# A change to a kernel

A Trainium2 kernel in raw Bass for eight cores. Each change is traced through the code before it is run; then its result is given, and at the end why.

## The inputs

From the reference program:

~~~python
kernel_name = 'mk_sandwich_d2_jaxref_1024_851b07'
~~~

The reference program's inputs, by name, type and shape, before any split over the cores:

~~~text
L0_attn_x: float32 [16, 2048, 1024]
L0_attn_wq_w: float32 [1024, 1024]
L0_attn_wq_b: float32 [1024]
L0_attn_wk_w: float32 [1024, 1024]
L0_attn_wk_b: float32 [1024]
L0_attn_wv_w: float32 [1024, 1024]
L0_attn_wv_b: float32 [1024]
L0_attn_wo_w: float32 [1024, 1024]
L0_attn_wo_b: float32 [1024]
L0_ffn_W_r: float32 [1024, 1024]
L0_ffn_W_k: float32 [1024, 1024]
L0_ffn_W_v: float32 [1024, 1024]
L0_ffn_mu_r: float32 [1024]
L0_ffn_mu_k: float32 [1024]
L1_attn_Wqkv: float32 [3072, 1024]
L1_attn_Wout: float32 [1024, 1024]
L1_ffn_w_gate: int32 [3072, 1024]
L1_ffn_w_up: int32 [3072, 1024]
L1_ffn_w_down: int32 [1024, 3072]
~~~

## The kernel

This version passes the check below. Parts that the changes do not touch are left out, as marked.

~~~python
import numpy as np
import ml_dtypes
from contextlib import ExitStack
import concourse.bass as bass
import concourse.mybir as mybir
from concourse.bass_utils import run_bass_kernel_spmd
F32 = mybir.dt.float32
BF16 = mybir.dt.bfloat16
I32 = mybir.dt.int32
ALU = mybir.AluOpType
AF = mybir.ActivationFunctionType
AX = mybir.AxisListType.X
NCORES = 8
D = 1024
SEQLEN = 2048
TOK = 4096
STRIPE = 512
NSTRIPE = TOK // STRIPE
TPS = 4
NCH = D // 128
H = 16
DH = 64
BS = 256
HID = 3072
EPS = 1e-5
class Sems:
    def __init__(self, nc, stack, tag):
        self.nc, self.stack, self.tag = nc, stack, tag
    def new(self, name):
        return self.stack.enter_context(self.nc.semaphore(f"{self.tag}_{name}"))
class Map:
    def __init__(self, nc, offset, end):
        self.nc, self.at, self.end = nc, offset, end
    def __call__(self, name, shape, dtype):
        size = shape[1] * (4 if dtype == F32 else 2)
        t = self.nc.alloc_sbuf_tensor_at(name, shape, dtype, offset=self.at)
        self.at += -(-size // 32) * 32
        assert self.at <= self.end, (name, self.at, self.end)
        return t[:]
class Stream:
    NXL, NXN, NXT = 2, 4, 2
    def __init__(self, nc, stack, sb):
        def new(name):
            return stack.enter_context(nc.semaphore(name))
        self.s_xl = [new(f"x_loaded{i}") for i in range(self.NXL)]
        self.s_xt = [new(f"x_again{i}") for i in range(self.NXT)]
        self.s_st = [new(f"stored{i}") for i in range(self.NXT)]
        self.s_mvi, self.s_lni = new("in_mean_var"), new("in_params")
        self.s_xn, self.s_T = new("xn"), new("dma_transposed")
        self.s_mvo, self.s_lno = new("out_mean_var"), new("out_params")
        self.s_ap = new("out_added")
        self.s_ident = new("ident_loaded")
        self.s_end = {e: new(f"end_{e}") for e in ("pe", "act", "dve", "pool", "sp")}
        self.ident = sb("c_ident", [128, 128], BF16)
        self.xl = [sb(f"c_xl{i}", [128, D], F32) for i in range(self.NXL)]
        self.xn = [sb(f"c_xn{i}", [128, D], BF16) for i in range(self.NXN)]
        self.xt = [sb(f"c_xt{i}", [128, D], F32) for i in range(self.NXT)]
        self.sti = sb("c_sti", [128, 48], F32)
        self.mvi = sb("c_mvi", [128, 8], F32)
        self.rsi = sb("c_rsi", [128, 4], F32)
        self.nbi = sb("c_nbi", [128, 4], F32)
        self.sto = sb("c_sto", [128, 48], F32)
        self.mvo = sb("c_mvo", [128, 8], F32)
        self.rso = sb("c_rso", [128, 4], F32)
        self.nbo = sb("c_nbo", [128, 4], F32)
        self.ve = sb("c_ve", [128, 1], F32)
        self.mhalf = sb("c_mhalf", [128, 1], F32)
    def wait_ended(self, e, me, k):
        for name in ("pe", "act", "dve", "pool", "sp"):
            if name != me:
                e.wait_ge(self.s_end[name], k)
    def leave(self, e, me):
        e.drain().then_inc(self.s_end[me], 1)
class Flow:
    def __init__(self, nc, stack, tag, st, cd, x_in, x_out, k, eps_out=EPS):
        self.tag, self.cd, self.k, self.st = tag, cd, k, st
        self.x_in, self.x_out, self.eps_out = x_in, x_out, eps_out
        self.N0 = 4 * NSTRIPE * k
        self.ident = st.ident
        self.sems = Sems(nc, stack, tag)
        self.s_T, self.s_lno, self.s_ap = st.s_T, st.s_lno, st.s_ap
        self.nbo, self.rso = st.nbo, st.rso
        self.next = None
    def in_pass(self, n):
        return n < 4 * NSTRIPE or self.next is not None
    def rows(self, n):
        if n >= 4 * NSTRIPE:
            n, x = n - 4 * NSTRIPE, self.x_out
        else:
            x = self.x_in
        return x[n * 128:(n + 1) * 128, :]
    def sp_x(self, e, n):
        st, g = self.st, self.N0 + n
        if g >= st.NXL:
            e.wait_ge(st.s_xn, g - st.NXL + 1)
        b = g - 4 * NSTRIPE
        if b >= 0:
            e.wait_ge(st.s_st[b % st.NXT], 16 * (b // st.NXT + 1))
        e.dma_start(st.xl[g % st.NXL], self.rows(n)).then_inc(
            st.s_xl[g % st.NXL], 16)
    def dve_stats_in(self, e, n):
        st, g = self.st, self.N0 + n
        q, x = g % 4, st.xl[g % st.NXL]
        e.wait_ge(st.s_xl[g % st.NXL], 16 * (g // st.NXL + 1))
        for hh in range(2):
            e.bn_stats(st.sti[:, q * 12 + hh * 6:q * 12 + hh * 6 + 6],
                       x[:, hh * 512:hh * 512 + 512])
        if g >= 4:
            e.wait_ge(st.s_lni, g - 3)
        e.drain()
        e.bn_aggr(st.mvi[:, 2 * q:2 * q + 2],
                  st.sti[:, q * 12:q * 12 + 12]).then_inc(st.s_mvi, 1)
    def pool_params(self, e, mv, rs, nb, q, eps):
        st = self.st
        e.tensor_scalar(st.ve, mv[:, 2 * q + 1:2 * q + 2], eps, None, ALU.add)
        e.drain()
        e.tensor_tensor(rs[:, q:q + 1], st.ve, st.mhalf, ALU.pow)
        e.drain()
        return e.tensor_scalar(nb[:, q:q + 1], mv[:, 2 * q:2 * q + 1],
                               rs[:, q:q + 1], -1.0, ALU.mult, ALU.mult)
    def pool_params_in(self, e, n):
        st, g = self.st, self.N0 + n
        e.wait_ge(st.s_mvi, g + 1)
        if g >= 4:
            e.wait_ge(st.s_xn, g - 3)
        self.pool_params(e, st.mvi, st.rsi, st.nbi, g % 4, EPS).then_inc(st.s_lni, 1)
    def act_xn(self, e, n):
        st, g = self.st, self.N0 + n
        q = g % 4
        e.wait_ge(st.s_lni, g + 1)
        if n >= 4:
            e.wait_ge(st.s_T, 16 * (self.tr_x(n - 4) + 1))
        e.activation(st.xn[g % st.NXN], st.xl[g % st.NXL], AF.Identity,
                     bias=st.nbi[:, q:q + 1],
                     scale=st.rsi[:, q:q + 1]).then_inc(st.s_xn, 1)
    def x_cols(self, n):
        if n >= 4 * NSTRIPE:
            return self.next.own_cols(n - 4 * NSTRIPE)
        return self.own_cols(n)
    def sp_tr(self, e, i, dst, src):
        if i >= 1:
            e.wait_ge(self.s_T, 16 * i)
        e.dma_start_transpose(dst, src).then_inc(self.s_T, 16)
    def sp_tr_x(self, e, n):
        st, g = self.st, self.N0 + n
        e.wait_ge(st.s_xn, g + 1)
        if n % 4 == 0:
            self.sp_wait_xnT(e, n // 4)
        self.sp_tr(e, self.tr_x(n), self.x_cols(n), st.xn[g % st.NXN])
    def sp_x_again(self, e, n):
        st, g = self.st, self.N0 + n
        r = g % st.NXT
        if g >= st.NXT:
            e.wait_ge(st.s_st[r], 16 * (g // st.NXT))
        e.dma_start(st.xt[r], self.rows(n)).then_inc(st.s_xt[r], 16)
    def dve_stats_out(self, e, n, half, src):
        q = n % 4
        e.bn_stats(self.st.sto[:, q * 12 + half * 6:q * 12 + half * 6 + 6], src)
    def dve_aggr_out(self, e, n):
        st, g = self.st, self.N0 + n
        q = g % 4
        if g >= 4:
            e.wait_ge(st.s_lno, g - 3)
        e.drain()
        e.bn_aggr(st.mvo[:, 2 * q:2 * q + 2],
                  st.sto[:, q * 12:q * 12 + 12]).then_inc(st.s_mvo, 1)
    def pool_params_out(self, e, n):
        st, g = self.st, self.N0 + n
        e.wait_ge(st.s_mvo, g + 1)
        self.pool_params(e, st.mvo, st.rso, st.nbo, g % 4,
                         self.eps_out).then_inc(st.s_lno, 1)
    def dve_add(self, e, n, halves):
        st, g = self.st, self.N0 + n
        q, xt = g % 4, st.xt[g % st.NXT]
        e.wait_ge(st.s_xt[g % st.NXT], 16 * (g // st.NXT + 1))
        e.wait_ge(st.s_lno, g + 1)
        e.tensor_scalar(xt, xt, st.nbo[:, q:q + 1], None, ALU.add)
        e.drain()
        for half in range(2):
            h = xt[:, half * 512:half * 512 + 512]
            e.scalar_tensor_tensor(h, halves[half], st.rso[:, q:q + 1], h,
                                   ALU.mult, ALU.add).then_inc(st.s_ap, 1)
    def act_norm(self, e, n):
        g, o = self.N0 + n, self.outb[n % 2]
        q = g % 4
        e.wait_ge(self.s_lno, g + 1)
        e.activation(o, o, AF.Identity, bias=self.nbo[:, q:q + 1],
                     scale=self.rso[:, q:q + 1]).then_inc(self.s_nrm, 1)
    def dve_final(self, e, n):
        st, g = self.st, self.N0 + n
        xt = st.xt[g % st.NXT]
        e.wait_ge(st.s_xt[g % st.NXT], 16 * (g // st.NXT + 1))
        e.wait_ge(self.s_nrm, n + 1)
        e.tensor_tensor(xt, xt, self.outb[n % 2], ALU.add).then_inc(st.s_ap, 2)
    def pool_store(self, e, n):
        st, g = self.st, self.N0 + n
        r = g % st.NXT
        e.wait_ge(st.s_ap, 2 * g + 2)
        e.dma_start(self.rows_out(n), st.xt[r]).then_inc(st.s_st[r], 16)
    def rows_out(self, n):
        return self.x_out[n * 128:(n + 1) * 128, :]
    @staticmethod
    def pool_load(e, sbuf, dram, cols, sem):
        e.dma_start(sbuf, dram.rearrange("(c p) h -> p c h", p=128)[:, :, cols]
                    ).then_inc(sem, 16)
class L0Attn(Flow):
    def __init__(self, nc, stack, sb, ps, st, cd, x_in, x_out, k):
        P = "p1"
        self.wq = sb(P + "_wq", [128, NCH * D], BF16)
        self.wk = sb(P + "_wk", [128, NCH * D], BF16)
        self.wv = sb(P + "_wv", [128, NCH * D], BF16)
        self.wo = sb(P + "_wo", [128, NCH * D], BF16)
        self.bq = sb(P + "_bq", [128, NCH], F32)
        self.bk = sb(P + "_bk", [128, NCH], F32)
        self.bvb = sb(P + "_bvb", [128, D], BF16)
        self.bob = sb(P + "_bob", [128, D], BF16)
        self.mask4 = sb(P + "_mask4", [128, 512], BF16)
        super().__init__(nc, stack, P, st, cd, x_in, x_out, k)
        self.xnT = sb(P + "_xnT", [128, NCH * 512], BF16)
        self.qf = sb(P + "_qf", [128, NCH * 512], BF16)
        self.kf = sb(P + "_kf", [128, TPS * D], BF16)
        self.vst = sb(P + "_vst", [128, TPS * D], BF16)
        self.ktm = sb(P + "_ktm", [128, TPS * D], BF16)
        self.sT = [sb(P + f"_sT{i}", [128, 2048], BF16) for i in range(2)]
        self.stb = [sb(P + f"_stb{i}", [128, 512], BF16) for i in range(2)]
        self.ofm = [sb(P + f"_ofm{i}", [128, D], BF16) for i in range(2)]
        self.outb = [sb(P + f"_out{i}", [128, D], F32) for i in range(2)]
        self.pj = [ps(P + f"_pj{i}", [128, 512], F32) for i in range(5)]
        self.po = [ps(P + f"_po{i}", [128, 512], F32) for i in range(2)]
        self.pst = ps(P + "_pst", [128, 512], F32)
        n = self.sems.new
        self.s_b, self.s_bb = n("bias"), [n("bias_v"), n("bias_o")]
        self.s_w = [n(f"w{i}") for i in range(8)]
        self.s_kmm, self.s_qmm, self.s_vmm = n("kmm"), n("qmm"), n("vmm")
        self.s_kf, self.s_qf, self.s_vf = n("kf"), n("qf"), n("vf")
        self.s_smm, self.s_msk = n("scores"), n("masked")
        self.s_omm, self.s_dmm = n("omm"), n("state_mm")
        self.s_scp, self.s_oev = n("state_bf16"), n("ofm")
        self.s_wmm, self.s_wf, self.s_nrm = n("wmm"), n("wf"), n("out_normed")
        self.ring = []
    def tr_k(self, s, t):
        return 4 + 8 * s + t
    def tr_x(self, n):
        return n if n < 4 else 8 * (n // 4) + n % 4
    def own_cols(self, n):
        t = n % 4
        return self.xnT.rearrange("p (c w) -> p c w", c=NCH)[
            :, :, t * 128:t * 128 + 128]
    def sp_wait_xnT(self, e, u):
        if u >= 1:
            e.wait_ge(self.s_vmm, 8 * u)
    def sp_tr_k(self, e, s, t):
        e.wait_ge(self.s_kf, 8 * s + 8)
        if s >= 1:
            e.wait_ge(self.s_dmm, 4 * s)
        self.sp_tr(e, self.tr_k(s, t),
                   self.ktm[:, t * D:(t + 1) * D].rearrange(
                       "p (c w) -> p c w", c=NCH),
                   self.kf[:, t * D:(t + 1) * D])
    def sp(self, e):
        cd = self.cd
        for t in range(2):
            self.sp_x(e, t)
        e.dma_start(self.bk, cd["l0a_bk"]).then_inc(self.s_b, 16)
        e.wait_ge(self.s_b, 16)
        e.dma_start(self.bq, cd["l0a_bq"]).then_inc(self.s_b, 16)
        e.wait_ge(self.s_b, 32)
        e.dma_start(self.mask4, cd["l0mask4"]).then_inc(self.s_b, 16)
        for t in range(TPS):
            self.sp_tr_x(e, t)
            if t < 2:
                self.sp_x(e, t + 2)
        for s in range(NSTRIPE):
            n = 4 * s
            self.sp_x(e, n + 4)
            self.sp_x(e, n + 5)
            if s >= 1:
                self.sp_x_again(e, n - 1)
            for t in range(TPS):
                self.sp_tr_k(e, s, t)
            self.sp_x(e, n + 6)
            self.sp_x(e, n + 7)
            for t in range(TPS):
                self.sp_tr_x(e, n + 4 + t)
                if t < 3:
                    self.sp_x_again(e, n + t)
        self.sp_x_again(e, 4 * NSTRIPE - 1)
    def pool_weight(self, e, i):
        w, d = ((self.wk, "l0a_wkT"), (self.wq, "l0a_wqT"),
                (self.wv, "l0a_wvT"), (self.wo, "l0a_woT"))[i // 2]
        cols = slice((i % 2) * 512, (i % 2) * 512 + 512)
        self.pool_load(e, w.rearrange("p (c h) -> p c h", c=NCH)[:, :, cols],
                       self.cd[d], cols, self.s_w[i])
    def pool(self, e):
        e.memset(self.st.mhalf, -0.5)
        self.pool_weight(e, 0)
        self.pool_weight(e, 1)
        for t in range(TPS):
            self.pool_params_in(e, t)
        for i in range(2, 6):
            self.pool_weight(e, i)
        e.dma_start(self.bvb, self.cd["l0a_bvb"]).then_inc(self.s_bb[0], 16)
        self.pool_weight(e, 6)
        self.pool_weight(e, 7)
        e.dma_start(self.bob, self.cd["l0a_bob"]).then_inc(self.s_bb[1], 16)
        for s in range(NSTRIPE):
            n = 4 * s
# ... lines 308 to 325 left out
    def take(self, e):
        g = len(self.ring)
        if g >= 5:
            sem, value = self.ring[g - 5]
            e.wait_ge(sem, value)
        return self.pj[g % 5]
    def pe_feat(self, e, s, co, w, sem, rel):
        bank = self.take(e)
        for c in range(NCH):
            ins = e.matmul(bank, w[:, c * D + co * 128:c * D + co * 128 + 128],
                           self.xnT[:, c * 512:(c + 1) * 512],
                           start=(c == 0), stop=(c == NCH - 1))
        ins.then_inc(sem, 1)
        self.ring.append((rel, 8 * s + co + 1))
    def pe_v(self, e, s, k):
        t, eh = k // 2, k % 2
        if s == 0 and k < 2:
            e.wait_ge(self.s_w[4 + eh], 16)
        bank = self.take(e)
        for c in range(NCH):
            ins = e.matmul(bank, self.xnT[:, c * 512 + t * 128:c * 512 + t * 128 + 128],
                           self.wv[:, c * D + eh * 512:c * D + eh * 512 + 512],
                           start=(c == 0), stop=(c == NCH - 1))
        ins.then_inc(self.s_vmm, 1)
        self.ring.append((self.s_vf, 8 * s + k + 1))
# ... lines 351 to 418 left out
    def pe_w(self, e, n):
        for eh in range(2):
            if n == 0:
                e.wait_ge(self.s_w[6 + eh], 16)
            bank = self.take(e)
            e.wait_ge(self.s_oev, 2 * n + 2)
            for c in range(NCH):
                ins = e.matmul(bank, self.ofm[n % 2][:, c * 128:(c + 1) * 128],
                               self.wo[:, c * D + eh * 512:c * D + eh * 512 + 512],
                               start=(c == 0), stop=(c == NCH - 1))
            ins.then_inc(self.s_wmm, 1)
            self.ring.append((self.s_wf, 2 * n + eh + 1))
# ... lines 431 to 462 left out
    def group_bank(self, s, kind, k):
        w, first = (2, 46 + 48 * (s - 1)) if s >= 1 else (0, 0)
        if kind == "k":
            g = first + k + (w if k >= 2 else 0)
        elif kind == "q":
            g = first + 8 + w + k
        elif kind == "v":
            g = first + w + (16, 16, 16, 16, 20, 20, 24, 24)[k] + k
        elif kind == "s":
            t, q = k // 4, k % 4
            g = first + w + (20, 26, 32, 38)[t] + q
        else:
            t, eh = k // 2, k % 2
            if t == 3:
                g = 46 + 48 * s + (2 if s + 1 < NSTRIPE else 0) + eh
            else:
                g = first + w + (36, 42, 44)[t] + eh
        return self.pj[g % 5]
    def act_k(self, e, s, co):
        e.wait_ge(self.s_kmm, 8 * s + co + 1)
        if s >= 1 and co == 0:
            e.wait_ge(self.s_T, 16 * (self.tr_k(s - 1, 3) + 1))
        if s == 0 and co == 0:
            e.wait_ge(self.s_b, 48)
        e.activation(
            self.kf.rearrange("p (t c w) -> p t c w", t=TPS, c=NCH)[:, :, co, :],
            self.group_bank(s, "k", co).rearrange("p (t w) -> p t w", t=TPS),
            AF.Identity, bias=self.bk[:, co:co + 1]).then_inc(self.s_kf, 1)
    def act_q(self, e, s, co):
        e.wait_ge(self.s_qmm, 8 * s + co + 1)
        e.activation(self.qf[:, co * 512:(co + 1) * 512],
                     self.group_bank(s, "q", co), AF.Identity,
                     bias=self.bq[:, co:co + 1]).then_inc(self.s_qf, 1)
    def act_state(self, e, n):
        e.wait_ge(self.s_dmm, n + 1)
        e.activation(self.stb[n % 2], self.pst, AF.Copy).then_inc(self.s_scp, 1)
    def act_o(self, e, n):
        for half in range(2):
            e.wait_ge(self.s_omm, 2 * n + half + 1)
            if n >= 2 and half == 0:
                e.wait_ge(self.s_wmm, 2 * n - 2)
            e.activation(self.ofm[n % 2][:, half * 512:half * 512 + 512],
                         self.po[half], AF.Copy).then_inc(self.s_oev, 1)
# ... lines 506 to 527 left out
    def dve_v(self, e, s, k):
        t, eh = k // 2, k % 2
        e.wait_ge(self.s_vmm, 8 * s + k + 1)
        if s == 0 and k == 0:
            e.wait_ge(self.s_bb[0], 16)
        e.tensor_tensor(self.vst[:, t * D + eh * 512:t * D + eh * 512 + 512],
                        self.group_bank(s, "v", k),
                        self.bvb[:, eh * 512:eh * 512 + 512],
                        ALU.add).then_inc(self.s_vf, 1)
    def dve_mask(self, e, n):
        for q in range(4):
            e.wait_ge(self.s_smm, 4 * n + q + 1)
            e.tensor_tensor(self.sT[n % 2][:, q * 512:(q + 1) * 512],
                            self.group_bank(n // 4, "s", 4 * (n % 4) + q),
                            self.mask4, ALU.mult).then_inc(self.s_msk, 1)
    def dve_w(self, e, n):
        o = self.outb[n % 2]
        if n == 0:
            e.wait_ge(self.s_bb[1], 16)
        e.drain()
        for eh in range(2):
            h = slice(eh * 512, eh * 512 + 512)
            e.wait_ge(self.s_wmm, 2 * n + eh + 1)
            e.tensor_tensor(o[:, h], self.group_bank(n // 4, "w", 2 * (n % 4) + eh),
                            self.bob[:, h], ALU.add).then_inc(self.s_wf, 1)
        e.drain()
        for eh in range(2):
            self.dve_stats_out(e, n, eh, o[:, eh * 512:eh * 512 + 512])
        self.dve_aggr_out(e, n)
    def pe_psum_read(self, e):
        e.wait_ge(self.s_wf, 8 * NSTRIPE)
        e.wait_ge(self.s_scp, 4 * NSTRIPE)
# ... lines 560 to 589 left out
class L0Ffn(Flow):
    W, OFF = 528, 16
    def __init__(self, nc, stack, sb, ps, st, cd, x_in, x_out, k):
        P = "p2"
# ... lines 594 to 597 left out
        self.muk = sb(P + "_muk", [128, NCH], F32)
        super().__init__(nc, stack, P, st, cd, x_in, x_out, k)
        self.xnT = [sb(P + f"_xnT{i}", [128, NCH * self.W], BF16) for i in range(2)]
        self.xr = sb(P + "_xr", [128, NCH * 512], BF16)
# ... lines 602 to 605 left out
        self.kact = sb(P + "_kact", [128, NCH * 512], BF16)
        self.outb = [sb(P + f"_out{i}", [128, D], F32) for i in range(2)]
        self.pj = [ps(P + f"_pj{i}", [128, 512], F32) for i in range(8)]
        n = self.sems.new
        self.s_mu = n("mu")
        self.s_w = [n(f"w{i}") for i in range(6)]
# ... lines 612 to 614 left out
        self.s_krel, self.s_ksq = n("krelu"), n("kact")
        self.s_rs, self.s_out, self.s_nrm = n("r"), n("out"), n("out_normed")
    def x3(self, u):
        return self.xnT[u % 2].rearrange("p (c w) -> p c w", c=NCH)
    @staticmethod
    def tr_x(n):
        return 64 + n
    def own_cols(self, n):
        o = self.OFF + (n % 4) * 128
        return self.x3(n // 4)[:, :, o:o + 128]
    def sp_wait_xnT(self, e, u):
        if u >= 2:
            e.wait_ge(self.s_xr, u - 1)
            e.wait_ge(self.s_carry, u)
    def sp(self, e):
        self.st.wait_ended(e, "sp", self.k)
        e.dma_start(self.mur, self.cd["l0f_mur"]).then_inc(self.s_mu, 16)
        e.wait_ge(self.s_mu, 16)
        e.dma_start(self.muk, self.cd["l0f_muk"]).then_inc(self.s_mu, 16)
        self.sp_x(e, 4)
        self.sp_x(e, 5)
        for s in range(NSTRIPE):
            n = 4 * s
            for t in range(TPS):
                self.sp_tr_x(e, n + 4 + t)
                if t < 2:
                    self.sp_x(e, n + 6 + t)
                elif s + 1 < NSTRIPE:
                    self.sp_x(e, n + 6 + t)
                if t >= 1:
                    self.sp_x_again(e, n + t - 1)
            self.sp_x_again(e, n + 3)
    def pool_weight(self, e, i):
        w, d = ((self.wk, "l0f_wkT"), (self.wr, "l0f_wrT"),
                (self.wv, "l0f_wvT"))[i // 2]
        cols = slice((i % 2) * 512, (i % 2) * 512 + 512)
        self.pool_load(e, w.rearrange("p (c h) -> p c h", c=NCH)[:, :, cols],
                       self.cd[d], cols, self.s_w[i])
    def pool_square(self, e, s, co):
        i = 8 * s + co
        e.wait_ge(self.s_krel, i + 1)
        if s >= 1 and co == 0:
            e.wait_ge(self.s_vmm, 8 * s)
        k = self.krelu[i % 2]
        e.tensor_tensor(self.kact[:, co * 512:(co + 1) * 512], k, k,
                        ALU.mult).then_inc(self.s_ksq, 1)
    def pool(self, e):
        self.st.wait_ended(e, "pool", self.k)
# ... lines 663 to 679 left out
    def g_k(s, co):
        return 24 * s + co
    @staticmethod
    def g_r(s, t, eh):
        return 24 * s + 8 + 4 * t + eh
    @staticmethod
    def g_v(s, t, eh):
        return 24 * s + 10 + 4 * t + eh
    def pe_bank(self, e, g):
        if g >= 8:
            s, k = (g - 8) // 24, (g - 8) % 24
            if k < 8:
                e.wait_ge(self.s_krel, 8 * s + k + 1)
            else:
                t, w = (k - 8) // 4, (k - 8) % 4
                e.wait_ge(self.s_rs if w < 2 else self.s_out,
                          8 * s + 2 * t + w % 2 + 1)
        return self.pj[g % 8]
    def pe_psum_read(self, e):
        e.wait_ge(self.s_out, 8 * NSTRIPE)
        e.wait_ge(self.s_rs, 8 * NSTRIPE)
# ... lines 701 to 737 left out
    def act_relu(self, e, s, co):
        i = 8 * s + co
        e.wait_ge(self.s_kmm, i + 1)
        if i >= 2:
            e.wait_ge(self.s_ksq, i - 1)
        e.activation(self.krelu[i % 2], self.pj[self.g_k(s, co) % 8],
                     AF.Relu).then_inc(self.s_krel, 1)
# ... lines 745 to 765 left out
    def dve_carry(self, e, u):
        o = self.OFF - 1
        if u % (NSTRIPE // 2) == 0:
            e.drain()
            if u == 0:
                self.st.wait_ended(e, "dve", self.k)
            e.memset(self.x3(u)[:, :, o:o + 1], 0.0).then_inc(self.s_carry, 1)
        else:
            e.drain()
            e.tensor_copy(self.x3(u)[:, :, o:o + 1],
                          self.x3(u - 1)[:, :, o + 512:o + 513]).then_inc(
                              self.s_carry, 1)
    def dve_mix_k(self, e, u, c0, c1):
# ... lines 779 to 783 left out
        d = self.dT.rearrange("p (c w) -> p c w", c=NCH)
        e.drain()
        e.tensor_tensor(d[:, c0:c1, :], x[:, c0:c1, self.OFF:self.OFF + 512],
                        x[:, c0:c1, self.OFF - 1:self.OFF + 511], ALU.subtract)
        e.drain()
        for c in range(c0, c1):
            ins = e.scalar_tensor_tensor(
                self.xk[:, c * 512:(c + 1) * 512], d[:, c, :],
                self.muk[:, c:c + 1], x[:, c, self.OFF - 1:self.OFF + 511],
                ALU.mult, ALU.add)
        if c1 == NCH:
            ins.then_inc(self.s_xk, 1)
    def dve_mix_r(self, e, u):
        x = self.x3(u)
        d = self.dT.rearrange("p (c w) -> p c w", c=NCH)
        if u >= 1:
            e.wait_ge(self.s_rmm, 8 * u)
        for c in range(NCH):
            ins = e.scalar_tensor_tensor(
                self.xr[:, c * 512:(c + 1) * 512], d[:, c, :],
                self.mur[:, c:c + 1], x[:, c, self.OFF - 1:self.OFF + 511],
                ALU.mult, ALU.add)
        ins.then_inc(self.s_xr, 1)
    def dve_out(self, e, n):
        s, t = n // 4, n % 4
        o = self.outb[n % 2]
        e.drain()
        for eh in range(2):
            h = slice(eh * 512, eh * 512 + 512)
            e.wait_ge(self.s_vmm, 2 * n + eh + 1)
            e.wait_ge(self.s_rs, 2 * n + eh + 1)
            e.tensor_tensor(o[:, h], self.pj[self.g_v(s, t, eh) % 8],
                            self.rsig[n % 2][:, h], ALU.mult).then_inc(self.s_out, 1)
            e.drain()
            self.dve_stats_out(e, n, eh, o[:, h])
        self.dve_aggr_out(e, n)
# ... lines 820 to 843 left out
class L1Attn(Flow):
    def __init__(self, nc, stack, sb, ps, st, cd, x_in, x_out, k):
        P = "p3"
# ... lines 847 to 851 left out
        self.cmask = sb(P + "_cmask", [128, 128], BF16)
        super().__init__(nc, stack, P, st, cd, x_in, x_out, k)
        self.xnT = [sb(P + f"_xnT{i}", [128, NCH * 512], BF16) for i in range(2)]
        self.raw = [sb(P + f"_raw{i}", [128, 2048], BF16) for i in range(2)]
# ... lines 856 to 862 left out
        self.ofm = [sb(P + f"_ofm{i}", [128, D], BF16) for i in range(2)]
        self.outb = [sb(P + f"_out{i}", [128, D], F32) for i in range(2)]
        self.nmx = sb(P + "_nmx", [128, 16], F32)
        self.rcp = sb(P + "_rcp", [128, 8], F32)
# ... lines 867 to 881 left out
    def dense_start(s):
        return 0 if s < 0 else 24 if s == 0 else 52 + 32 * (s - 1)
    def g_q(self, u, co):
        return self.dense_start(u - 1) + co
    def g_k(self, u, co):
        return self.dense_start(u - 1) + 8 + (4 if u >= 2 else 0) + co
    def g_v(self, u, t, eh):
        k = 2 * t + eh
        if u == 0:
            return 16 + k
        return self.dense_start(u - 1) + 16 + (4 if u >= 2 else 0) + k + (
            4 if k >= 4 else 0)
    def g_w(self, s, t, eh):
        last = NSTRIPE - 1
        if t >= 2:
            k = 2 * (t - 2) + eh
            if s == last:
                return self.dense_start(last) + 8 + k
            return self.dense_start(s + 1) + (0 if s + 1 == last else 8) + k
        k = 2 * t + eh
        if s == last:
            return self.dense_start(last) + 4 + k
        return self.dense_start(s) + 20 + (4 if s >= 1 else 0) + k
    @staticmethod
    def tr_start(s):
        return 104 if s == 0 else 110 + 8 * (s - 1) - (4 if s == NSTRIPE else 0)
    def tr_x(self, n):
        u, t = n // 4, n % 4
        if u < 2:
            return 96 + n
        return self.tr_start(u - 2) + (2 if u >= 3 else 0) + t
    def tr_o(self, s, t):
        if t >= 2:
            return self.tr_start(s + 1) + t - 2
        return self.tr_start(s) + (2 if s >= 1 else 0) + (
            4 if s <= NSTRIPE - 2 else 0) + t
    def own_cols(self, n):
        t = n % 4
        return self.xnT[(n // 4) % 2].rearrange("p (c w) -> p c w", c=NCH)[
            :, :, t * 128:t * 128 + 128]
    def sp_wait_xnT(self, e, u):
        if u >= 2:
            e.wait_ge(self.s_mm, self.g_v(u - 2, 3, 1) + 1)
    def sp_tr_o(self, e, s, t):
        b = t // 2
        e.wait_ge(self.s_on, 16 * s + 8 * b + 8)
        if t >= 2:
            e.wait_ge(self.s_mm, self.g_w(s, t - 2, 1) + 1)
        elif s >= 1:
            e.wait_ge(self.s_mm, self.g_w(s - 1, t + 2, 1) + 1)
        self.sp_tr(e, self.tr_o(s, t),
                   self.ofm[t % 2].rearrange("p (c w) -> p c w", c=NCH),
                   self.otm[b][:, (t % 2) * D:(t % 2) * D + D])
    def sp_swap(self, e, u, r):
        i = 4 * u + r
        e.wait_ge(self.s_ev, (self.g_q(u, 4 * r + 3) if r < 2 else
                              self.g_k(u, 4 * r - 5)) + 1)
        if i >= 2:
            e.wait_ge(self.s_rot, i - 1)
        for q in range(4):
            e.dma_start(self.swp[i % 2][32 * q:32 * q + 32, :],
                        self.raw[i % 2][32 * (q ^ 1):32 * (q ^ 1) + 32, :]
                        ).then_inc(self.s_sw[i % 2], 16)
    def sp(self, e):
        self.st.wait_ended(e, "sp", self.k)
        e.dma_start(self.cmask, self.cd["l1cmask"]).then_inc(self.s_tab[2], 16)
        self.sp_x(e, 4)
        self.sp_x(e, 5)
        for n in range(4, 8):
            self.sp_tr_x(e, n)
            if n < 6:
                self.sp_x(e, n + 2)
            if n == 5:
                self.sp_swap(e, 0, 0)
        for r in range(1, 4):
            self.sp_swap(e, 0, r)
        for s in range(NSTRIPE):
            more, nxt = s + 2 <= NSTRIPE, s + 1 < NSTRIPE
            n = 4 * s + 8
            if more:
                self.sp_x(e, n)
                self.sp_x(e, n + 1)
            if s >= 1:
                self.sp_tr_o(e, s - 1, 2)
                self.sp_tr_o(e, s - 1, 3)
                self.sp_x_again(e, 4 * s - 2)
                self.sp_x_again(e, 4 * s - 1)
            if nxt:
                self.sp_swap(e, s + 1, 0)
            if more:
                self.sp_tr_x(e, n)
                self.sp_x(e, n + 2)
                self.sp_tr_x(e, n + 1)
                self.sp_x(e, n + 3)
                self.sp_tr_x(e, n + 2)
            if nxt:
                self.sp_swap(e, s + 1, 1)
            if more:
                self.sp_tr_x(e, n + 3)
            if nxt:
                self.sp_swap(e, s + 1, 2)
            self.sp_tr_o(e, s, 0)
            self.sp_tr_o(e, s, 1)
            self.sp_x_again(e, 4 * s)
            self.sp_x_again(e, 4 * s + 1)
            if nxt:
                self.sp_swap(e, s + 1, 3)
        last = NSTRIPE - 1
        self.sp_tr_o(e, last, 2)
        self.sp_tr_o(e, last, 3)
        self.sp_x_again(e, 4 * last + 2)
        self.sp_x_again(e, 4 * last + 3)
    def pool_weight(self, e, i):
        w, d, j = ((self.wqkv, "l1a_wqkvT", i) if i < 6 else
                   (self.wout, "l1a_woutT", i - 6))
        cols = slice(j * 512, j * 512 + 512)
        self.pool_load(e, w.rearrange("p (c h) -> p c h", c=NCH)[:, :, cols],
                       self.cd[d], cols, self.s_w[i])
    def pool_tables(self, e):
        e.dma_start(self.cosT, self.cd["l1cos"]).then_inc(self.s_tab[0], 16)
        e.dma_start(self.ssT, self.cd["l1sin"]).then_inc(self.s_tab[1], 16)
    def pool_out(self, e, n):
        self.pool_params_out(e, n)
        self.pool_store(e, n)
# ... lines 1006 to 1027 left out
    def pe_bank(self, e, g):
        if g >= 4:
            e.wait_ge(self.s_ev, g - 3)
        return self.pj[g % 4]
    def pe_qk(self, e, u, co, woff, g):
        if u == 0 and co % 4 == 0:
            e.wait_ge(self.s_w[(woff + co * 128) // 512], 16)
        bank = self.pe_bank(e, g)
        for c in range(NCH):
            o = c * self.W3 + woff + co * 128
            ins = e.matmul(bank, self.wqkv[:, o:o + 128],
                           self.xnT[u % 2][:, c * 512:(c + 1) * 512],
                           start=(c == 0), stop=(c == NCH - 1))
        ins.then_inc(self.s_mm, 1)
    def pe_v(self, e, u, t, eh):
        if u == 0 and t == 0:
            e.wait_ge(self.s_w[4 + eh], 16)
        bank = self.pe_bank(e, self.g_v(u, t, eh))
        for c in range(NCH):
            o = c * self.W3 + 2 * D + eh * 512
            ins = e.matmul(bank,
                           self.xnT[u % 2][:, c * 512 + t * 128:c * 512 + t * 128 + 128],
                           self.wqkv[:, o:o + 512],
                           start=(c == 0), stop=(c == NCH - 1))
        ins.then_inc(self.s_mm, 1)
    def pe_w(self, e, s, t, eh):
        if s == 0 and t == 0:
            e.wait_ge(self.s_w[6 + eh], 16)
        if eh == 0:
            e.wait_ge(self.s_T, 16 * (self.tr_o(s, t) + 1))
        bank = self.pe_bank(e, self.g_w(s, t, eh))
        for c in range(NCH):
            ins = e.matmul(bank, self.ofm[t % 2][:, c * 128:(c + 1) * 128],
                           self.wout[:, c * D + eh * 512:c * D + eh * 512 + 512],
                           start=(c == 0), stop=(c == NCH - 1))
        ins.then_inc(self.s_mm, 1)
# ... lines 1064 to 1091 left out
    def pe_probT(self, e, i):
        e.wait_ge(self.s_exp, i + 1)
        if i >= 1:
            e.wait_ge(self.s_pte, i)
        for k in range(6):
            ins = e.transpose(self.ppt[:, k * 128:(k + 1) * 128],
                              self.prob[i % 2][:, k * 128:(k + 1) * 128],
                              self.ident)
        ins.then_inc(self.s_pt, 1)
# ... lines 1101 to 1123 left out
    def pe_psum_read(self, e):
        e.wait_ge(self.s_ev, self.g_w(NSTRIPE - 1, 3, 1) + 1)
        e.wait_ge(self.s_on, 16 * NSTRIPE)
# ... lines 1127 to 1129 left out
        for co in range(NCH):
            self.pe_qk(e, 0, co, 0, self.g_q(0, co))
        for co in range(NCH):
# ... lines 1133 to 1172 left out
    def act_raw(self, e, u, r, co, g):
        i = 4 * u + r
        e.wait_ge(self.s_mm, g + 1)
        if i >= 2 and co % 4 == 0:
            e.wait_ge(self.s_rot, i - 1)
        e.activation(self.raw[i % 2][:, (co % 4) * 512:(co % 4) * 512 + 512],
                     self.pj[g % 4], AF.Copy,
                     scale=DH ** -0.5 if r < 2 else 1.0).then_inc(self.s_ev, 1)
    def act_v(self, e, u, t, eh):
        g = self.g_v(u, t, eh)
        e.wait_ge(self.s_mm, g + 1)
        if u >= 2 and eh == 0:
            e.wait_ge(self.s_omm, 16 * (u - 1))
        e.activation(
            self.v1[u % 2].rearrange("p (t h c) -> p t h c", t=TPS, h=H)
            [:, t, 8 * eh:8 * eh + 8, 0:64],
            self.pj[g % 4].rearrange("p (h c) -> p h c", c=64),
            AF.Copy).then_inc(self.s_ev, 1)
    def act_w(self, e, s, t, eh):
        g, n = self.g_w(s, t, eh), 4 * s + t
        e.wait_ge(self.s_mm, g + 1)
        if n >= 2 and eh == 0:
            e.wait_ge(self.s_ap, 2 * (self.N0 + n) - 2)
        e.activation(self.outb[n % 2][:, eh * 512:eh * 512 + 512],
                     self.pj[g % 4], AF.Copy).then_inc(self.s_ev, 1)
    def act_probT(self, e, i):
        e.wait_ge(self.s_pt, i + 1)
        if i >= 2:
            e.wait_ge(self.s_omm, i - 1)
        e.activation(self.probT[i % 2], self.ppt, AF.Copy).then_inc(self.s_pte, 1)
    def act_exp(self, e, i):
        e.wait_ge(self.s_max, i + 1)
        if i >= 2:
            e.wait_ge(self.s_pt, i - 1)
        m = (i % 4) * 4
        for hi in range(2):
            for qt, (c0, c1) in enumerate(((0, 128), (128, 384))):
                ins = e.activation(
                    self.prob[i % 2][:, hi * 384 + c0:hi * 384 + c1],
                    self.psc[:, hi * 512 + c0:hi * 512 + c1], AF.Exp,
                    bias=self.nmx[:, m + 2 * qt + hi:m + 2 * qt + hi + 1])
        ins.then_inc(self.s_exp, 1)
    def act(self, e):
        self.st.wait_ended(e, "act", self.k)
        for co in range(NCH):
# ... lines 1218 to 1220 left out
        for co in range(NCH):
# ... lines 1222 to 1256 left out
    def dve_rope(self, e, u, r):
# ... lines 1258 to 1265 left out
        if i == 0:
            e.wait_ge(self.s_tab[0], 16)
            e.wait_ge(self.s_tab[1], 16)
        e.wait_ge(self.s_ev, (self.g_q(u, 4 * r + 3) if r < 2 else
                              self.g_k(u, 4 * r - 5)) + 1)
        if u >= 2:
# ... lines 1272 to 1275 left out
        e.drain()
        e.tensor_tensor(dst, dst, swp, ALU.add).then_inc(self.s_rot, 1)
    def dve_max(self, e, i):
        e.wait_ge(self.s_smm, i + 1)
        if i >= 4:
            e.wait_ge(self.s_exp, i - 3)
        m = (i % 4) * 4
        sc = self.psc.rearrange("p (h c) -> p h c", h=2)
        e.tensor_reduce(self.nmx[:, m:m + 2], sc[:, :, 0:128], AX, ALU.max,
                        negate=True)
        e.tensor_reduce(self.nmx[:, m + 2:m + 4], sc[:, :, 128:384], AX,
                        ALU.max, negate=True).then_inc(self.s_max, 1)
    def dve_norm(self, e, i):
# ... lines 1289 to 1298 left out
        e.tensor_tensor(
            self.otm[b].rearrange("p (q h c) -> p q h c", q=2, h=H)
            [:, :, 2 * p:2 * p + 2, :], o[:, :, :, 0:64],
            rc.unsqueeze(3).to_broadcast([128, 2, 2, 64]),
            ALU.mult).then_inc(self.s_on, 1)
    def dve_stats(self, e, n):
        s, t = n // 4, n % 4
        for eh in range(2):
            e.wait_ge(self.s_ev, self.g_w(s, t, eh) + 1)
            self.dve_stats_out(e, n, eh, self.outb[n % 2][:, eh * 512:eh * 512 + 512])
        self.dve_aggr_out(e, n)
    def dve_out(self, e, n):
        self.dve_add(e, n, [self.outb[n % 2][:, h * 512:h * 512 + 512]
                            for h in range(2)])
# ... lines 1313 to 1352 left out
class L1Ffn(Flow):
    def __init__(self, nc, stack, sb, ps, st, cd, x_in, x_out, k):
        P = "p4"
# ... lines 1356 to 1376 left out
    def tr_x(n):
        return 152 + n if n < 4 else 160 + n
    def own_cols(self, n):
        t = n % TPS
        return self.xnT.rearrange("p (c w) -> p c w", c=NCH)[
            :, :, t * 128:t * 128 + 128]
    def sp_wait_xnT(self, e, u):
        e.wait_ge(self.s_umm, 24 * u)
    def sp(self, e):
        for s in range(NSTRIPE):
            if s + 1 < NSTRIPE:
                for t in range(TPS):
                    self.sp_x(e, 4 * s + 4 + t)
            self.sp_x_again(e, 4 * s)
            self.sp_x_again(e, 4 * s + 1)
            if s + 1 < NSTRIPE:
                for t in range(TPS):
                    self.sp_tr_x(e, 4 * s + 4 + t)
            self.sp_x_again(e, 4 * s + 2)
            self.sp_x_again(e, 4 * s + 3)
    def pool_w_in(self, e, b):
        for w, d, sem in ((self.wg[b], "l1f_wgT", self.s_wg[b]),
                          (self.wu[b], "l1f_wuT", self.s_wu[b])):
            self.pool_load(e, w.rearrange("p (c h) -> p c h", c=NCH),
                           self.cd[d], slice(b * 768, b * 768 + 768), sem)
    def pool_w_out(self, e, b):
        self.pool_load(e, self.wd[b].rearrange("p (c d) -> p c d", c=6),
                       self.cd["l1f_wdT"][b * 768:b * 768 + 768, :],
                       slice(0, D), self.s_wd[b])
# ... lines 1406 to 1420 left out
    def act(self, e):
        self.st.wait_ended(e, "act", self.k)
        for s in range(NSTRIPE):
            for hc in range(self.NHC):
                i = 24 * s + hc
                e.wait_ge(self.s_gmm, i + 1)
                if i >= 2:
                    e.wait_ge(self.s_ha, i - 1)
                e.activation(self.silu[hc % 2], self.pg[(2 * hc) % 4], AF.Silu,
                             scale=1.0 / 127.0).then_inc(self.s_sil, 1)
                if s + 1 < NSTRIPE and hc in (7, 11, 15, 19):
                    self.act_xn(e, 4 * s + 4 + (hc - 7) // 4)
    def dve(self, e):
        self.st.wait_ended(e, "dve", self.k)
        for s in range(NSTRIPE):
            for hc in range(self.NHC):
# ... lines 1437 to 1441 left out
                e.tensor_tensor(self.hact[hc],
                                self.pg[(2 * hc + 1) % 4],
                                self.silu[hc % 2], ALU.mult).then_inc(self.s_ha, 1)
                if s + 1 < NSTRIPE and hc in (4, 8, 12, 16):
                    self.dve_stats_in(e, 4 * s + 4 + (hc - 4) // 4)
# ... lines 1447 to 1454 left out
    def pe(self, e):
        self.prev.pe_psum_read(e)
        for s in range(NSTRIPE):
# ... lines 1458 to 1474 left out
            for t in range(TPS):
                for eh in range(2):
                    g = 8 * s + 2 * t + eh
                    if g >= 3:
                        e.wait_ge(self.s_ap, 2 * self.N0 + g - 2)
                    for hc in range(self.NHC):
                        if t == 0 and eh == 0:
# ... lines 1482 to 1497 left out
    def __init__(self, nc, offset, end, own):
        self.row = Map(nc, offset, end)
        self.own = own
    def __call__(self, name, shape, dtype):
        for prefix, at in self.own:
            if name.startswith(prefix):
                return at(name, shape, dtype)
        return self.row(name, shape, dtype)
def _host_prep(inputs):
# ... lines 1507 to 1509 left out
    def T(a):
        return np.ascontiguousarray(np.asarray(a).T)
# ... lines 1512 to 1519 left out
    shared["l0a_bvb"] = np.ascontiguousarray(np.tile(
        np.asarray(inputs["L0_attn_wv_b"]).astype(f32, copy=False)[None, :],
        (128, 1)))
    shared["l0a_bob"] = np.ascontiguousarray(np.tile(
# ... lines 1524 to 1551 left out
    shared["l0mask4"] = np.ascontiguousarray(
        np.tile((ck <= cq).astype(bf16), (1, 4)))
# ... lines 1554 to 1556 left out
    shared["l1cos"] = np.ascontiguousarray(np.tile(np.cos(ang), (4, 1))
# ... lines 1558 to 1564 left out
W_SHAPES = {
# ... lines 1566 to 1579 left out
def build_program():
    nc = bass.Bass("TRN2", target_bir_lowering=False)
    stack = ExitStack()
    cd = {}
    for name in sorted(W_SHAPES):
        shp, dt = W_SHAPES[name]
        cd[name] = nc.dram_tensor(name, shp, dt, kind="ExternalInput").ap()
    st = Stream(nc, stack, Map(nc, SB0, ARENA))
    x_first = nc.dram_tensor("x_in", [TOK, D], F32, kind="ExternalInput").ap()
    y_last = nc.dram_tensor("y", [TOK, D], F32, kind="ExternalOutput").ap()
    xs = [x_first] + [nc.dram_tensor(f"xmid{k}", [TOK, D], F32,
# ... lines 1591 to 1615 left out
    for k, cls in enumerate((L0Attn, L0Ffn, L1Attn, L1Ffn)):
        with ExitStack() as own:
            def ps(n, shape, dt, own=own):
                return own.enter_context(nc.psum_tensor(n, shape, dt))[:]
# ... lines 1620 to 1622 left out
    with nc.Block() as blk:
        @blk.tensor
        def _(e):
            e.wait_ge(st.s_ident, 16)
            for p in passes:
                p.pe(e)
                st.leave(e, "pe")
        @blk.scalar
        def _(e):
            for p in passes:
                p.act(e)
                st.leave(e, "act")
        @blk.vector
        def _(e):
            for p in passes:
                p.dve(e)
                st.leave(e, "dve")
        @blk.gpsimd
        def _(e):
            for p in passes:
                p.pool(e)
                st.leave(e, "pool")
        @blk.sync
        def _(e):
            e.dma_start(st.ident, cd["ident"]).then_inc(st.s_ident, 16)
            for p in passes:
                p.sp(e)
                st.leave(e, "sp")
# ... lines 1651 to 1666 left out
~~~

## The check

Each version is built for the chip and then run in the instruction-level simulator with its race detector on. The run must end, and the outputs must be finite and agree with the reference within bounds. A version can fail by a data race, a semaphore race, a deadlock, NaN or inf, wrong values, a read of memory that it has not written, or a refusal by the build. The simulator fills memory that was never written with NaN and refuses most reads of bytes that still belong to an earlier tile.

## Change 1, to the kernel above

~~~diff
--- before.py
+++ after.py
@@ -43,12 +43,14 @@
         def new(name):
             return stack.enter_context(nc.semaphore(name))
         self.s_xl = [new(f"x_loaded{i}") for i in range(self.NXL)]
+        self.s_x23 = [new("x_loaded_tile2"), new("x_loaded_tile3")]
         self.s_xt = [new(f"x_again{i}") for i in range(self.NXT)]
         self.s_st = [new(f"stored{i}") for i in range(self.NXT)]
         self.s_mvi, self.s_lni = new("in_mean_var"), new("in_params")
         self.s_xn, self.s_T = new("xn"), new("dma_transposed")
         self.s_mvo, self.s_lno = new("out_mean_var"), new("out_params")
         self.s_ap = new("out_added")
+        self.s_pp, self.pp = new("params_step"), 0
         self.s_ident = new("ident_loaded")
         self.s_end = {e: new(f"end_{e}") for e in ("pe", "act", "dve", "pool", "sp")}
         self.ident = sb("c_ident", [128, 128], BF16)
@@ -65,6 +67,12 @@
         self.nbo = sb("c_nbo", [128, 4], F32)
         self.ve = sb("c_ve", [128, 1], F32)
         self.mhalf = sb("c_mhalf", [128, 1], F32)
+    def xbuf(self, g):
+        return self.xt[g - 2] if g in (2, 3) else self.xl[g % self.NXL]
+    def xsem(self, g):
+        if g in (2, 3):
+            return self.s_x23[g - 2], 16
+        return self.s_xl[g % self.NXL], 16 * (g // self.NXL + (g < 4))
     def wait_ended(self, e, me, k):
         for name in ("pe", "act", "dve", "pool", "sp"):
             if name != me:
@@ -91,17 +99,17 @@
         return x[n * 128:(n + 1) * 128, :]
     def sp_x(self, e, n):
         st, g = self.st, self.N0 + n
-        if g >= st.NXL:
+        if g >= 4:
             e.wait_ge(st.s_xn, g - st.NXL + 1)
         b = g - 4 * NSTRIPE
         if b >= 0:
             e.wait_ge(st.s_st[b % st.NXT], 16 * (b // st.NXT + 1))
-        e.dma_start(st.xl[g % st.NXL], self.rows(n)).then_inc(
-            st.s_xl[g % st.NXL], 16)
+        e.dma_start(st.xbuf(g), self.rows(n)).then_inc(st.xsem(g)[0], 16)
     def dve_stats_in(self, e, n):
         st, g = self.st, self.N0 + n
-        q, x = g % 4, st.xl[g % st.NXL]
-        e.wait_ge(st.s_xl[g % st.NXL], 16 * (g // st.NXL + 1))
+        q, x = g % 4, st.xbuf(g)
+        loaded, count = st.xsem(g)
+        e.wait_ge(loaded, count)
         for hh in range(2):
             e.bn_stats(st.sti[:, q * 12 + hh * 6:q * 12 + hh * 6 + 6],
                        x[:, hh * 512:hh * 512 + 512])
@@ -112,10 +120,13 @@
                   st.sti[:, q * 12:q * 12 + 12]).then_inc(st.s_mvi, 1)
     def pool_params(self, e, mv, rs, nb, q, eps):
         st = self.st
-        e.tensor_scalar(st.ve, mv[:, 2 * q + 1:2 * q + 2], eps, None, ALU.add)
-        e.drain()
-        e.tensor_tensor(rs[:, q:q + 1], st.ve, st.mhalf, ALU.pow)
-        e.drain()
+        e.tensor_scalar(st.ve, mv[:, 2 * q + 1:2 * q + 2], eps, None,
+                        ALU.add).then_inc(st.s_pp, 1)
+        e.wait_ge(st.s_pp, st.pp + 1)
+        e.tensor_tensor(rs[:, q:q + 1], st.ve, st.mhalf, ALU.pow).then_inc(
+            st.s_pp, 1)
+        e.wait_ge(st.s_pp, st.pp + 2)
+        st.pp += 2
         return e.tensor_scalar(nb[:, q:q + 1], mv[:, 2 * q:2 * q + 1],
                                rs[:, q:q + 1], -1.0, ALU.mult, ALU.mult)
     def pool_params_in(self, e, n):
@@ -130,7 +141,7 @@
         e.wait_ge(st.s_lni, g + 1)
         if n >= 4:
             e.wait_ge(st.s_T, 16 * (self.tr_x(n - 4) + 1))
-        e.activation(st.xn[g % st.NXN], st.xl[g % st.NXL], AF.Identity,
+        e.activation(st.xn[g % st.NXN], st.xbuf(g), AF.Identity,
                      bias=st.nbi[:, q:q + 1],
                      scale=st.rsi[:, q:q + 1]).then_inc(st.s_xn, 1)
     def x_cols(self, n):
@@ -152,6 +163,8 @@
         r = g % st.NXT
         if g >= st.NXT:
             e.wait_ge(st.s_st[r], 16 * (g // st.NXT))
+        else:
+            e.wait_ge(st.s_xn, g + 3)
         e.dma_start(st.xt[r], self.rows(n)).then_inc(st.s_xt[r], 16)
     def dve_stats_out(self, e, n, half, src):
         q = n % 4
@@ -197,6 +210,18 @@
         r = g % st.NXT
         e.wait_ge(st.s_ap, 2 * g + 2)
         e.dma_start(self.rows_out(n), st.xt[r]).then_inc(st.s_st[r], 16)
+    def dve_norm_out(self, e, n):
+        g, o = self.N0 + n, self.outb[n % 2]
+        q = g % 4
+        e.wait_ge(self.s_lno, g + 1)
+        e.tensor_scalar(o, o, self.rso[:, q:q + 1], self.nbo[:, q:q + 1],
+                        ALU.mult, ALU.add).then_inc(self.s_nrm, 1)
+    def pool_final(self, e, n):
+        st, g = self.st, self.N0 + n
+        xt = st.xt[g % st.NXT]
+        e.wait_ge(st.s_xt[g % st.NXT], 16 * (g // st.NXT + 1))
+        e.wait_ge(self.s_nrm, n + 1)
+        e.tensor_tensor(xt, xt, self.outb[n % 2], ALU.add).then_inc(st.s_ap, 2)
     def rows_out(self, n):
         return self.x_out[n * 128:(n + 1) * 128, :]
     @staticmethod
@@ -229,7 +254,8 @@
         self.po = [ps(P + f"_po{i}", [128, 512], F32) for i in range(2)]
         self.pst = ps(P + "_pst", [128, 512], F32)
         n = self.sems.new
-        self.s_b, self.s_bb = n("bias"), [n("bias_v"), n("bias_o")]
+        self.s_b = [n("bias_k"), n("bias_q"), n("mask")]
+        self.s_bb = [n("bias_v"), n("bias_o")]
         self.s_w = [n(f"w{i}") for i in range(8)]
         self.s_kmm, self.s_qmm, self.s_vmm = n("kmm"), n("qmm"), n("vmm")
         self.s_kf, self.s_qf, self.s_vf = n("kf"), n("qf"), n("vf")
@@ -259,17 +285,13 @@
                    self.kf[:, t * D:(t + 1) * D])
     def sp(self, e):
         cd = self.cd
-        for t in range(2):
+        for t in range(TPS):
             self.sp_x(e, t)
-        e.dma_start(self.bk, cd["l0a_bk"]).then_inc(self.s_b, 16)
-        e.wait_ge(self.s_b, 16)
-        e.dma_start(self.bq, cd["l0a_bq"]).then_inc(self.s_b, 16)
-        e.wait_ge(self.s_b, 32)
-        e.dma_start(self.mask4, cd["l0mask4"]).then_inc(self.s_b, 16)
+        e.dma_start(self.bk, cd["l0a_bk"]).then_inc(self.s_b[0], 16)
+        e.dma_start(self.bq, cd["l0a_bq"]).then_inc(self.s_b[1], 16)
+        e.dma_start(self.mask4, cd["l0mask4"]).then_inc(self.s_b[2], 16)
         for t in range(TPS):
             self.sp_tr_x(e, t)
-            if t < 2:
-                self.sp_x(e, t + 2)
         for s in range(NSTRIPE):
             n = 4 * s
             self.sp_x(e, n + 4)
@@ -280,10 +302,11 @@
                 self.sp_tr_k(e, s, t)
             self.sp_x(e, n + 6)
             self.sp_x(e, n + 7)
+            self.sp_x_again(e, n)
+            self.sp_x_again(e, n + 1)
             for t in range(TPS):
                 self.sp_tr_x(e, n + 4 + t)
-                if t < 3:
-                    self.sp_x_again(e, n + t)
+            self.sp_x_again(e, n + 2)
         self.sp_x_again(e, 4 * NSTRIPE - 1)
     def pool_weight(self, e, i):
         w, d = ((self.wk, "l0a_wkT"), (self.wq, "l0a_wqT"),
@@ -483,13 +506,15 @@
         if s >= 1 and co == 0:
             e.wait_ge(self.s_T, 16 * (self.tr_k(s - 1, 3) + 1))
         if s == 0 and co == 0:
-            e.wait_ge(self.s_b, 48)
+            e.wait_ge(self.s_b[0], 16)
         e.activation(
             self.kf.rearrange("p (t c w) -> p t c w", t=TPS, c=NCH)[:, :, co, :],
             self.group_bank(s, "k", co).rearrange("p (t w) -> p t w", t=TPS),
             AF.Identity, bias=self.bk[:, co:co + 1]).then_inc(self.s_kf, 1)
     def act_q(self, e, s, co):
         e.wait_ge(self.s_qmm, 8 * s + co + 1)
+        if s == 0 and co == 0:
+            e.wait_ge(self.s_b[1], 16)
         e.activation(self.qf[:, co * 512:(co + 1) * 512],
                      self.group_bank(s, "q", co), AF.Identity,
                      bias=self.bq[:, co:co + 1]).then_inc(self.s_qf, 1)
@@ -537,6 +562,8 @@
     def dve_mask(self, e, n):
         for q in range(4):
             e.wait_ge(self.s_smm, 4 * n + q + 1)
+            if n == 0 and q == 0:
+                e.wait_ge(self.s_b[2], 16)
             e.tensor_tensor(self.sT[n % 2][:, q * 512:(q + 1) * 512],
                             self.group_bank(n // 4, "s", 4 * (n % 4) + q),
                             self.mask4, ALU.mult).then_inc(self.s_msk, 1)
~~~

### Trace

1. The hunks, in order.
 - `Stream.__init__`: adds `s_x23` (two semaphores), `s_pp` and the Python counter `pp`.
 - `xbuf`/`xsem`: tiles g = 2, 3 live in `xt[0]`, `xt[1]` on `s_x23`; other tiles stay in `xl[g % 2]`.
 - `sp_x`, `dve_stats_in`, `act_xn`: use these helpers; the slot wait starts at g = 4.
 - `pool_params`: two Pool drains become increments of `s_pp` and waits on it.
 - `sp_x_again`: for g < 2, a new wait on `s_xn`.
 - `dve_norm_out`, `pool_final`: new methods.
 - `L0Attn`: `s_b` becomes three semaphores; `sp` loads four tiles at once and moves the `sp_x_again` calls.
 - `act_k`, `act_q`, `dve_mask`: wait on their own `s_b[i]`.

2. Counts on `s_xl`. `16 * (g // self.NXL + (g < 4))` gives 16 for g = 0 and g = 1, 32 for g = 4, 48 for g = 6, 64 for g = 8. The loads on `s_xl[0]` are g = 0, 4, 6, 8, so g = 8 is the fourth load and 64 is right. At g = 32 the formula gives 256; the loads are 0 and 4, 6, ..., 32, which is 1 + 15 = 16 loads, or 256. Odd tiles count alike. `s_x23[0]` and `s_x23[1]` each get one increment of 16.

3. Reuse of `xl`. Tile 4 waits `s_xn >= 3` and overwrites tile 0; tile 5 waits `s_xn >= 4` and overwrites tile 1. Tile 6 waits `s_xn >= 5`, which covers tile 4. Can load 4 satisfy the wait of 16 meant for load 0? It starts only after `act_xn` of tile 2, which follows the DVE statistics of tile 0 through `s_mvi` and `s_lni`. The wait of 16 has passed by then.

4. Reuse of `xt`. Tiles 2 and 3 are DMA-loaded there without a wait, as the first writers. `sp_x_again(0)` overwrites `xt[0]` and now has `e.wait_ge(st.s_xn, g + 3)`, so `s_xn >= 3`: `act_xn` of tile 2 is done. For `xt[1]` the value is 4, tile 3. Is the DVE read of `xt[0]` ordered too? The chain `bn_stats`, drain, `bn_aggr` on `s_mvi`, Pool on `s_lni`, ACT on `s_xn` covers it, and it covers the load itself. `s_xt[0]` still counts only `sp_x_again` loads, so `16 * (g // st.NXT + 1)` holds.

5. `pool_params`. First call: `ve` written, `s_pp` = 1, wait 1; `rs` written, `s_pp` = 2, wait 2; then `pp` = 2. The second call waits 3 and 4. All increments and waits are on Pool, in one traced stream, and `st` is shared by the four passes, so the count runs on. The next write of `ve` follows the wait for the `pow` that read it. `rs` is complete before `nb` is computed. The `s_lni` or `s_lno` increment comes after both.

6. What else did the removed drains order? `e.memset(self.st.mhalf, -0.5)` opens the Pool stream, and `mhalf` is read by the first `pow`. Formerly a drain stood between them; now there is only the wait for the `tensor_scalar` that follows the memset. Is the memset certain to have landed? By the Trainium skill's GPSIMD page each Q7 core serves its own 16 partitions of every instruction and starts the next once its share is finished; its hazard concerns partitions that a different core wrote. Memset, `tensor_scalar` and `pow` all use the same [128, 1] partitions, so each core reads its own write, and the `tensor_scalar` completion is waited on. Does the check accept a later instruction's increment for an earlier one? In `dve_max`, two reductions write different columns of `nmx` and only the second has `then_inc(self.s_max, 1)`, yet ACT reads both; `act_exp` and `dve_mix_r` use the same form. Those are on DVE and ACT rather than Pool, so some doubt remains for Pool. No printed line makes this a fault. Left-out `pool` code that relied on these drains cannot be judged.

7. The split of `s_b`. `bk` is read in `act_k` after `s_b[0] >= 16`; `bq` in `act_q` after `s_b[1] >= 16` at s = 0, co = 0; `mask4` in `dve_mask` after `s_b[2] >= 16` at n = 0, q = 0. Later reads follow on the same engine. Each semaphore has one DMA in flight, so dropping the SP waits between the three loads mixes no counts. The old wait at `s_b >= 48` reached DVE only indirectly; the new one is direct.

8. SP order in stripe 0. Four loads, three constants, `sp_tr_x` of 0 to 3 (waits `s_xn` 1 to 4), `sp_x(4)`, `sp_x(5)`, `sp_tr_k` of 0 to 3, `sp_x(6)`, `sp_x(7)`, `sp_x_again(0)` and `(1)`, `sp_tr_x` of 4 to 7, `sp_x_again(2)`. Transpose indices stay 0..3, 4..7, 8..11, matching `tr_x` and `tr_k`. The first four loads no longer wait for anything, so the front cannot stall. `sp_x_again(0)` and `(1)` find `s_xn` past 4 already.

9. Middle stripe, s = 1, n = 4. `sp_x_again(3)` waits for the store of tile 1. After `sp_tr_k` and `sp_x(10)`, `sp_x(11)`, `sp_x_again(4)` waits for store 2 and `(5)` for store 3, now ahead of `sp_tr_x(8)`. Can store 3 need that transpose? `group_bank` puts the tile 3 output product at g = 46 + 2 + eh = 48, 49, between k1 and k2 of stripe 1, and `xnT` for stripe 1 was filled by transposes 4 to 7 of the tiles. `xt[1]` for tile 3 was loaded by `sp_x_again(3)`, earlier on SP. The transpose of tile 8 feeds stripe 2, and `act_xn(12)` through `tr_x(8)`. Input loads through tile 11 are already issued. No printed cycle appears.

10. The call moved later: `sp_x_again(n + 2)` is now after `sp_tr_x(n + 7)`, which waits for `s_xn`, 12 in stripe 1. A cycle needs `dve_final(6)`, or work behind it, ahead of the statistics of tile 11 on DVE, or a matching order on Pool or ACT. The bodies of `dve`, `act` and `pool` are left out, so their order cannot be read. The PE order helps: the tile 6 output product is the last group of stripe 1, and k0 of stripe 2, which needs transpose 11, follows it. Statistics for tile 11 therefore belong to work before the end of the stripe, while the add for tile 6 also needs the statistics, Pool parameters and `act_norm` after that product. The natural order has tile 11 first.

11. Last stripe, s = 7, n = 28. `sp_x(32)` waits for store 0 of this pass, long past. `sp_x(35)` waits `s_xn >= 34` and store 3. `sp_x_again(28)` waits for store 26, `(29)` for 27, `(30)` for 28, and the final `(31)` for 29. Load 27 was issued at the head of the stripe. Transposes 64 to 67 match `L0Ffn.tr_x`. The pass ends with all 32 reloads issued.

12. Small checks. `dve_norm_out` and `pool_final` have no caller in the diff, so they emit nothing unless a printed caller exists, and none does. Semaphores grow by two, one and two, five in all; no SBUF or PSUM tile is added. `xt` and `xl` have equal shape and dtype, so the statistics and ACT operands stay legal.

13. Weighing. Buffers, counts and constants close on printed lines. The riskiest new access is the load of tile 2 into `xt[0]` against `sp_x_again(0)`, closed by `e.wait_ge(st.s_xn, g + 3)`. What remains is the later `sp_x_again(n + 2)` against unseen DVE order, then the `mhalf` ordering. Neither is shown to fail, so the forecast is a pass.

Verdict before the run: it passes the check (chance of passing: 82 in 100).

### Result

The version passed the check.

## Why change 1 passed

A near version failed with a semaphore race:

~~~text
SemaphoreRace: DVE (I-21254) waits for semaphore $100 x_loaded0 >= 16, which can be met by SP (I-28426) (incremented it to 16) and also by SP (I-28428) (incremented it to 32): on hardware the wait may pass after either.
~~~

From that version to this one:

~~~diff
--- before.py
+++ after.py
@@ -44,4 +44,5 @@
             return stack.enter_context(nc.semaphore(name))
         self.s_xl = [new(f"x_loaded{i}") for i in range(self.NXL)]
+        self.s_x23 = [new("x_loaded_tile2"), new("x_loaded_tile3")]
         self.s_xt = [new(f"x_again{i}") for i in range(self.NXT)]
         self.s_st = [new(f"stored{i}") for i in range(self.NXT)]
@@ -69,4 +70,8 @@
     def xbuf(self, g):
         return self.xt[g - 2] if g in (2, 3) else self.xl[g % self.NXL]
+    def xsem(self, g):
+        if g in (2, 3):
+            return self.s_x23[g - 2], 16
+        return self.s_xl[g % self.NXL], 16 * (g // self.NXL + (g < 4))
     def wait_ended(self, e, me, k):
         for name in ("pe", "act", "dve", "pool", "sp"):
@@ -100,9 +105,10 @@
         if b >= 0:
             e.wait_ge(st.s_st[b % st.NXT], 16 * (b // st.NXT + 1))
-        e.dma_start(st.xbuf(g), self.rows(n)).then_inc(st.s_xl[g % st.NXL], 16)
+        e.dma_start(st.xbuf(g), self.rows(n)).then_inc(st.xsem(g)[0], 16)
     def dve_stats_in(self, e, n):
         st, g = self.st, self.N0 + n
         q, x = g % 4, st.xbuf(g)
-        e.wait_ge(st.s_xl[g % st.NXL], 16 * (g // st.NXL + 1))
+        loaded, count = st.xsem(g)
+        e.wait_ge(loaded, count)
         for hh in range(2):
             e.bn_stats(st.sti[:, q * 12 + hh * 6:q * 12 + hh * 6 + 6],
~~~

The change lets all four first-stripe loads start at once: `sp_x` now waits only `if g >= 4:`, and tiles 2 and 3 go to `xt[0]` and `xt[1]`. The easiest place to break was the completion count. In the near version tiles 0 and 2 both increment `s_xl[0]`, with no wait between the two loads, so the DVE wait for `x_loaded0 >= 16` can be met by either. The message says so: one SP increment takes it to 16, the other to 32. These are the loads of tiles 0 and 2, the first two that `sp_x` issues on that semaphore. By the Trainium skill's DMA page, engine completions of two DMAs in flight can fill one count together, so 16 need not mean that tile 0 has landed.

Here `return self.s_x23[g - 2], 16` gives tiles 2 and 3 one semaphore each. `s_xl[0]` then gets tiles 0, 4, 6, and `16 * (g // self.NXL + (g < 4))` asks for 16, 32, 48. Tile 4 starts only after `s_xn >= 3`, hence after the wait for 16 has passed.

The borrowed buffers are protected by `e.wait_ge(st.s_xn, g + 3)`: reload 0 waits for 3, reload 1 for 4, after ACT has read tiles 2 and 3.

On a chip. No chip run of this version is shown, and a pass in the simulator leaves that open.

The trace in hindsight. The forecast was right. Steps 2 to 4 decided it: one load in flight per semaphore, and `xt` rewritten only after tiles 2 and 3 were normalised. Step 9 has `sp_x_again(4)` "waits for store 2 and `(5)` for store 3", and step 11 gives `(31)` as 29. The wait is `16 * (g // st.NXT)` on slot g % 2: for g = 4 the value 32 means stores 0 and 2, so store 2; for g = 5, store 3; for 31, store 29. These numbers hold. Steps 9 and 10 rest partly on left-out `dve`, `act` and `pool`; the result settles their cycle doubt and, for the checker only, the `mhalf` doubt of step 6.

To carry over. When a change lets several DMA loads start without the wait that kept them apart, check that each load in flight has its own semaphore, or that every load a wait does not count is ordered after that wait or after the loads it counts, recount later waits on the old one, and check that a borrowed buffer's next writer is ordered after its last reader.
